# A change to a kernel

A Trainium2 kernel in raw Bass. Each change is traced through the code before it is run; then its result is given, and at the end why.

## The inputs

From the reference program:

~~~python
kernel_name = 'mk_xattn_seq_d4_seqx_r2_4c1af9'
~~~

The reference program's inputs, by name, type and shape:

~~~text
x: float32 [8, 512, 512]
ctx_2048: float32 [8, 512, 1024]
mask_S_fk1: float32 [512]
mask_S_fk0: float32 [512]
L0_xattn_Wq: float32 [512, 1024]
L0_xattn_Wk: float32 [1024, 1024]
L0_xattn_Wv: float32 [1024, 1024]
L0_xattn_Wo: float32 [1024, 512]
L0_xattn_bo: float32 [512]
L0_xattn_token_indices_A: int32 [2]
L0_xattn_token_indices_B: int32 [2]
L1_xattn_wq: float32 [512, 512]
L1_xattn_wk: float32 [1024, 128]
L1_xattn_wv: float32 [1024, 128]
L1_xattn_wo: float32 [512, 512]
L1_xattn_norm_w: float32 [512]
L2_xattn_wq: float32 [512, 512]
L2_xattn_wk: float32 [1024, 128]
L2_xattn_wv: float32 [1024, 128]
L2_xattn_wo: float32 [512, 512]
L2_xattn_norm_w: float32 [512]
L3_xattn_wq: float32 [512, 512]
L3_xattn_wk: float32 [1024, 128]
L3_xattn_wv: float32 [1024, 128]
L3_xattn_wo: float32 [512, 512]
L3_xattn_norm_w: float32 [512]
~~~

## The kernel

This version passes the check below. Parts that the changes do not touch are left out, as marked.

~~~python
from contextlib import ExitStack, contextmanager
import concourse.bass as bass
from concourse import mybir
P = 128
W = 512
F32 = mybir.dt.float32
F32R = mybir.dt.float32r
I32 = mybir.dt.int32
ALU = mybir.AluOpType
ACT = mybir.ActivationFunctionType
AX = mybir.AxisListType
B = 8
C = 512
CT = 1024
S = 512
INNER0 = 1024
INNER = 512
KV = 128
LAYERS = 3
PROJ = INNER0 + LAYERS * KV
KT = S // P
QT = S // P
CK = C // P
EPS = 1e-5
SUPPRESS = 20.0
DMA = 16
SHIFT = 96
# ... lines 28 to 40 stand in the diff
        def sem(n):
            return mem.enter_context(nc.semaphore(f"{name}_{n}"))
        w_hi = sb("w_hi", [P, KC, PROJ], F32R)
# ... lines 44 to 169 stand in the diff
        self.d = head
        self.T = inner // P
        self.H = P // head
        self.shared = shared_kv
        self.PASS = 4 * head // P
        self.NS = self.H // 2 * KT
        self.M = self.H * QT
        self.KHEADS = 1 if shared_kv else self.H
# ... lines 178 to 184 stand in the diff
    scale = d ** -0.5
    UT = T // RING
    PRE = (KT - 1, KT - 2) if has_norm else (KT,)
    SUMS = sum(PRE) - len(PRE)
# ... lines 189 to 191 left out
    PARTS, EARLY = 4, (3 if has_norm else 2)
    SPLIT_AT = T - AHEAD
    XT = CK if has_norm else CK // 2
    XC = CK // XT
# ... lines 196 to 199 left out
    RS = 4 if kind.shared else 1
    RES = 4 if kind.shared else 2
    UR = CK // RES
    with ExitStack() as mem:
        def sb(n, shape, dt):
# ... lines 205 to 216 stand in the diff
        qn_lo = sb("qn_lo", [P, S], F32R)
        a_hi = sb("a_hi", [P, T, S], F32R)
        a_lo = sb("a_lo", [P, T, S], F32R)
        q_ops = sb("q_ops", [P, RING, H, PASS, S], F32R)
        k_ops = sb("k_ops", [P, RING, kind.KHEADS, PASS, S], F32R)
        v = sb("v", [P, KT, P], F32)
        probs = sb("probs", [P, NS, 2, S], F32)
        sums = sb("sums", [P, H // 2, 2, S], F32) if has_norm else probs[:, 0:H // 2]
# ... lines 225 to 247 left out
        ps = mem.enter_context(nc.psum_tensor(f"{name}_ps", [P, 8, W], F32))
        OUTB, DENB = 6, 7
        TURNB, QB = 4, 5
        MAXB = (4, 5, 4, 5, 7, 4, 5, 7, 4, 5, 7, 4, 5, 4, 5, 4) if has_norm else (4, 5, 4, 5, 7, 4, 5, 4)
        SUMB = MAXB[(NS + 1) % M]
        OB = (4, 5, 2, 3)
# ... lines 254 to 258 left out
        rows_set = sem("rows_set")
        w_in = [sem(f"w_in{i}") for i in range(2)]
        nw_in = sem("nw_in")
        w_rounded = sem("w_rounded")
        w_split = sem("w_split")
        x_in_s = sem("x_in")
        x_hi_done = sem("x_hi_done")
        x_split = sem("x_split")
# ... lines 267 to 293 left out
        stored = [sem(f"stored{i}") for i in range(RES)]
# ... lines 295 to 302 left out
        def place(it, t):
# ... lines 304 to 306 left out
        WCH = 2 * T * P * CK // (4 * W)
        HALF = WCH // 2
        def chunk(w, c):
            src = w.rearrange("(k p) n -> p k n", p=P)
            n = src.shape[1] // HALF
            return src[:, (c % HALF) * n:(c % HALF + 1) * n, :]
        def raw_chunk(c, slot):
            n = (CK if c < HALF else T) // HALF
            return w_raw[:, slot, :].rearrange("p (k n) -> p k n", k=n), range((c % HALF) * n, (c % HALF + 1) * n)
# ... lines 316 to 318 left out
        def _(sp):
            def load_k(it, t, n=None):
                s = t % RING
                b, l = (0, 0) if n is None else (n % B, n // B)
                for i, part in enumerate((0, 1, 0)):
                    at = (i * d) % P
                    dst = as_f32(k_ops[at:at + d, s, :, (i * d) // P, :])
                    if kind.shared:
                        src = k_scratch[b, INNER0 // P + l, part][t * d:(t + 1) * d, :]
                        src = src.rearrange("(h p) s -> p h s", h=1)
                    else:
                        src = k_scratch[b, t, part].rearrange("(h p) s -> p h s", h=H)
                    sp.dma_start(dst, src).then_inc(k_in[s], DMA)
            def load_q(it, t):
                s = t % RING
                sp.wait_ge(q_lo, it * T + t + 1)
                for h in range(H):
                    for i, part in enumerate((qn_hi, qn_hi, qn_lo)):
                        at = (i * d) % P
                        sp.dma_start(as_f32(q_ops[at:at + d, s, h, (i * d) // P, :]),
                                     as_f32(part[h * d:(h + 1) * d, :])).then_inc(q_in[s], DMA)
            def load_v(t, n=None):
                b, l = (0, 0) if n is None else (n % B, n // B)
                src = v_scratch[b].rearrange("k p n -> p k n")
                if kind.shared:
                    sp.dma_start(v[:, :, :], src[:, :, bass.ds(INNER0 + l * KV, KV)]).then_inc(v_in, DMA)
                else:
                    sp.dma_start(v[:, :, :], src[:, :, t * P:(t + 1) * P]).then_inc(v_in, DMA)
# ... lines 347 to 354 stand in the diff
                sp.dma_start(bo_cols[:, :], bias["bo"]).then_inc(rows_in, DMA)
                for i, m in enumerate(("mask_a", "mask_b")):
                    sp.dma_start(spare[i:i + 1, 4, :], bias[m].rearrange("(a s) -> a s", a=1)).then_inc(rows_in, DMA)
                for i, m in enumerate(("tok_a", "tok_b")):
                    sp.dma_start(tok_i[:, 2 * i:2 * i + 2], bias[m].rearrange("(a s) -> a s", a=1))\
                        .then_inc(rows_in, DMA)
                for t in range(AHEAD):
                    load_k(0, t)
# ... lines 363 to 369 stand in the diff
                q_rows = as_f32(q_ops[:, :, :, PASS - 1, :]).rearrange("p s h n -> p (s h) n")
                k_rows = as_f32(k_ops[:, :, :, PASS - 1, :]).rearrange("p s h n -> p (s h) n")
                sp.dma_start(q_rows[BIAS:BIAS + 2], spread(b_hi)).then_inc(rows_set, DMA)
                sp.dma_start(q_rows[BIAS + 2:BIAS + 4], spread(b_lo)).then_inc(rows_set, DMA)
# ... lines 374 to 387 stand in the diff
            load_v(0)
            if has_norm:
                sp.wait_ge(x_split, 1)
                sp.wait_ge(sq_step, 1)
                load_x(1, 0)
                sp.wait_ge(w_split, 1)
                sp.dma_start(w_raw[:, 0, :].rearrange("p (k n) -> p k n", k=T), chunk(wo[0], 1))\
                    .then_inc(w_in[0], DMA)
            for t in range(AHEAD):
                load_q(0, t)
            with sp.Fori(0, N) as it:
                nxt = (it + 1) % N
                for t in range(T):
# ... lines 401 to 403 left out
                    if t == LOAD_AT:
                        sp.wait_ge(x_split, (it + 1 + EARLIER) * XC)
                        for i in range(RES):
                            sp.wait_ge(stored[i], 1 + it * (UR * DMA))
                        load_x((it + 1 + EARLIER) % B, 0)
                    if t == 0 and has_norm:
                        with sp.If(it % B == B - 1):
                            sp.wait_ge(w_split, 2 * (it // B) + 2)
                            sp.dma_start(w_raw[:, 0, :].rearrange("p (k n) -> p k n", k=CK),
                                         chunk(wq[nxt // B], 0)).then_inc(w_in[0], DMA)
                            sp.dma_start(nw[:, :], norm_w[nxt // B]).then_inc(nw_in, DMA)
                    if t == LOAD_AT and has_norm:
                        with sp.If(it % B == B - 1):
                            sp.wait_ge(w_split, 2 * (it // B) + 3)
                            sp.dma_start(w_raw[:, 0, :].rearrange("p (k n) -> p k n", k=T),
                                         chunk(wo[nxt // B], 1)).then_inc(w_in[0], DMA)
                    if t == SPLIT_AT:
                        for c in range(1, XC):
                            sp.wait_ge(x_split, (it + 1) * XC + c)
                            load_x(nxt % B, c)
                    if t == T - 1:
                        src = x_in[it % B]
                        sp.wait_ge(added, CK + it * CK)
                        if not has_norm:
                            sp.wait_ge(x_split, (it + 2) * XC)
                        for o in range(RS):
                            sp.dma_start(x_res[:, o, :], src[o * P:(o + 1) * P, :]).then_inc(res_in[o], DMA)
                    if not kind.shared:
                        sp.wait_ge(pv, 1 + (it * T + t + 1) * KT)
# ... lines 433 to 435 left out
                if kind.shared:
                    sp.wait_ge(pv, 1 + (it + 1) * (T * KT))
                    load_v(0, nxt)
                for o in range(CK):
                    sp.wait_ge(added, CK + it * CK + o + 1)
                    sp.dma_start(x_out[it % B][o * P:(o + 1) * P, :], results[:, o % RES, :])\
                        .then_inc(stored[o % RES], DMA)
# ... lines 443 to 447 left out
            for i in range(RES):
                sp.wait_ge(stored[i], 1 + N * UR * DMA)
            sp.wait_ge(x_in_s, (N + 1 + EARLIER) * XC * DMA)
            if has_norm:
                sp.wait_ge(w_in[0], (2 * L + 2) * DMA)
# ... lines 453 to 455 left out
                sp.wait_ge(q_in[t], ring_count(N, t) * (3 * H * DMA))
            sp.wait_ge(v_in, (N + 1 if kind.shared else N * T + 1) * DMA)
        @block.gpsimd
        def _(pool):
# ... lines 460 to 465 stand in the diff
                               pattern=[[-1, P]], channel_multiplier=1).then_inc(consts, 1)
            if not has_norm:
                pool.iota(key_no_i, pattern=[[1, S]], base=0, channel_multiplier=0).then_inc(consts, 1)
                pool.wait_ge(consts, 3)
                pool.memset(as_f32(k_ops[X0:SHIFT, :, :, PASS - 1, :]), 0.0).then_inc(consts, 1)
            def sum_squares(n):
                for k in range(1, CK):
                    pool.wait_ge(sq_step, n * SQ + k)
                    pool.tensor_tensor(sq[:, 0, :], sq[:, 0, :], sq[:, k, :], ALU.add).then_inc(sq_step, 1)
            def sum_probs(it, t):
                for i in range(1, max(PRE)):
                    for hp in (hp for hp in range(H // 2) if i < PRE[hp]):
                        n = i * (H // 2) + hp
                        if n == H // 2 and not has_norm:
                            pool.wait_ge(pv, 1 + (it * T + t) * KT + 1)
# ... lines 481 to 485 left out
            def rest_q(it, t):
                if has_norm:
                    pool.wait_ge(q_hi, it * T + t + 1)
                    pool.tensor_tensor(qn_lo[:, :], qf[:, :], as_f32(qn_hi[:, :]), ALU.subtract).then_inc(q_lo, 1)
# ... lines 490 to 510 left out
        def _(act):
            def round_chunk(c, slot, count, l=0):
                act.wait_ge(w_in[slot], count * DMA)
                raw, ks = raw_chunk(c, slot)
                if c < HALF and has_norm:
                    act.wait_ge(nw_in, (l + 1) * DMA)
                for i, k in enumerate(ks):
                    if c < HALF and has_norm:
                        ins = act.activation(wq_hi[:, k, :], raw[:, i, :], ACT.Copy, scale=nw[:, k:k + 1])
                    else:
                        ins = act.activation((wq_hi if c < HALF else wo_hi)[:, k, :], raw[:, i, :], ACT.Copy)
                ins.then_inc(w_rounded, 1)
            def round_x(n, c):
                act.wait_ge(x_in_s, (n * XC + c + 1) * DMA)
                act.activation(x_hi[:, c * XT:(c + 1) * XT, :], x_raw[:, :, :], ACT.Copy).then_inc(x_hi_done, 1)
            def squares(n):
                act.wait_ge(x_in_s, (n + 1) * DMA)
# ... lines 528 to 531 left out
            def round_q(it, t, first=False):
# ... lines 533 to 539 left out
                if has_norm:
                    act.activation(qn_hi[:, :], qf[:, :], ACT.Copy).then_inc(q_hi, 1)
                else:
                    act.activation(qn_hi[:, :], bank(QB), ACT.Copy, scale=scale).then_inc(q_hi, 1)
            def shift(it, t):
                act.wait_ge(turned, it * T + t + 1)
                for h in range(H):
                    ins = act.activation(q_ops[SHIFT:SHIFT + 1, t % RING, h, PASS - 1, :],
                                         ps[32 * h:32 * h + 1, TURNB, :], ACT.Copy)
                ins.then_inc(shifted, 1)
            def round_output(it, t):
                act.wait_ge(normed, 1 + it * T + t + 1)
                act.activation(a_hi[:, t, :], stage[:, t % 2, :], ACT.Copy).then_inc(o_hi, 1)
            if has_norm:
                round_x(0, 0)
# ... lines 555 to 571 stand in the diff
            with act.Fori(0, N) as it:
                for t in range(T):
                    for s in range(NS):
                        act.wait_ge(scored, 1 + (it * T + t) * NS + s + 1)
                        act.activation(probs[:, s], ps[:, 2 * (s % 2):2 * (s % 2) + 2, :], ACT.Exp)\
                            .then_inc(exped, 1)
                        if t == SPLIT_AT and s in ((3,) if has_norm else (1, 3)):
                            round_x(it + 1, 0 if has_norm else s // 2)
# ... lines 580 to 602 left out
        def _(dve):
            dve.memset(max_cols[:, :], 0.0).then_inc(consts_v, 1)
            dve.memset(ones[:, :], 1.0).then_inc(consts_v, 1)
            dve.memset(as_f32(q_ops[X0:P, :, :, PASS - 1, :]), 0.0).then_inc(consts_v, 1)
            dve.memset(as_f32(k_ops[SHIFT:P, :, :, PASS - 1, :]), 1.0).then_inc(consts_v, 1)
# ... lines 608 to 631 left out
            def rest_chunk(c, slot, count):
                dve.wait_ge(w_rounded, count)
                raw, ks = raw_chunk(c, slot)
                hi, lo = (wq_hi, wq_lo) if c < HALF else (wo_hi, wo_lo)
                for i, k in enumerate(ks):
                    if c < HALF and has_norm:
                        ins = dve.scalar_tensor_tensor(out=lo[:, k, :], in0=raw[:, i, :], scalar=nw[:, k:k + 1],
                                                       in1=as_f32(hi[:, k, :]), op0=ALU.mult, op1=ALU.subtract)
                    else:
                        ins = dve.tensor_tensor(lo[:, k, :], raw[:, i, :], as_f32(hi[:, k, :]), ALU.subtract)
                ins.then_inc(w_split, 1)
# ... lines 643 to 650 left out
            def take_q(it, t, first=False):
# ... lines 652 to 657 left out
                else:
                    dve.wait_ge(q_hi, it * T + t + 1)
                    dve.scalar_tensor_tensor(out=qn_lo[:, :], in0=bank(QB), scalar=scale, in1=as_f32(qn_hi[:, :]),
                                             op0=ALU.mult, op1=ALU.subtract).then_inc(q_lo, 1)
# ... lines 662 to 666 left out
            def split_x(n, c):
                dve.wait_ge(x_hi_done, n * XC + c + 1)
                dve.tensor_tensor(x_lo[:, c * XT:(c + 1) * XT, :], x_raw[:, :, :],
                                  as_f32(x_hi[:, c * XT:(c + 1) * XT, :]), ALU.subtract).then_inc(x_split, 1)
            def reciprocals(it, t, parts):
                n = S // PARTS
                for i in parts:
                    if i == 0:
                        dve.wait_ge(den_done, it * T + t + 1)
                        if not has_norm and t < 2:
                            dve.wait_ge(stored[t], 1 + it * (2 * DMA))
# ... lines 678 to 683 left out
                dve.tensor_tensor(stage[:, t % 2, :], bank(OUTB), stage[:, t % 2, :], ALU.mult).then_inc(normed, 1)
            if has_norm:
                split_x(0, 0)
                rest_chunk(0, 0, 1)
# ... lines 688 to 702 stand in the diff
                for t in range(T):
                    for n in range(M):
                        reduce_max(*place(it, t + 1), n)
                        if has_norm and t == 0 and n == NS:
# ... lines 707 to 736 left out
                for o in range(CK):
                    dve.wait_ge(o_proj, it * CK + o + 1)
                    dve.wait_ge(res_in[o % RS], (it * (CK // RS) + o // RS + 1) * DMA)
# ... lines 740 to 748 left out
        def _(pe):
# ... lines 750 to 753 left out
            def project_q(it, t, tiles=range(CK), first=False):
# ... lines 755 to 760 left out
                for k in tiles:
                    for i, (w, x) in enumerate(((wq_hi, x_hi), (wq_hi, x_lo), (wq_lo, x_hi))):
                        last = pe.matmul(bank(QB), w[:, k, t * P:(t + 1) * P], x[:, k, :],
# ... lines 764 to 766 left out
            def maxima(it, t, n):
# ... lines 768 to 774 left out
                for p in range(PASS):
                    last = pe.matmul(bank(MAXB[n]), q_ops[0:rows(p), s, h, p, q * P:(q + 1) * P],
                                     k_ops[0:rows(p), s, k_head(h), p, :], start=(p == 0), stop=(p == PASS - 1))
                last.then_inc(smax, 1)
            def turn(it, t):
                pe.wait_ge(reduced, (it * T + t + 1) * M)
                for q in range(QT):
                    last = pe.transpose(ps[:, TURNB, q * P:(q + 1) * P], max_cols[:, q:q + P], ident[:, :])
                last.then_inc(turned, 1)
            def scores(it, t, n):
# ... lines 785 to 789 left out
                for j in range(2):
                    h = 2 * hp + j
                    for p in range(PASS):
                        last = pe.matmul(bank(2 * (n % 2) + j), k_ops[:, s, k_head(h), p, kt * P:(kt + 1) * P],
                                         q_ops[:, s, h, p, :], start=(p == 0), stop=(p == PASS - 1))
                last.then_inc(scored, 1)
            def outputs(it, t, kt):
# ... lines 797 to 804 left out
                for h in range(H):
                    c0 = (t if kind.shared else h) * d
                    last = pe.matmul(ps[h * d:(h + 1) * d, OUTB, :], v[:, kt, c0:c0 + d],
                                     probs[:, kt * (H // 2) + h // 2, h % 2, :],
                                     start=(kt == 0), stop=(kt == KT - 1), skip_group_check=True)
                last.then_inc(pv, 1)
            def denominators(it, t):
                pe.wait_ge(summed, (it * T + t + 1) * SUMS)
                for kt in (0, *range(min(PRE), KT)):
                    for h in (h for h in range(H) if kt == 0 or kt >= PRE[h // 2]):
                        rhs = probs[:, kt * (H // 2) + h // 2, h % 2, :] if kt else sums[:, h // 2, h % 2, :]
                        last = pe.matmul(ps[h * d:(h + 1) * d, DENB, :], ones[:, 0:d], rhs, start=(kt == 0),
                                         stop=(kt == KT - 1 or PRE[h // 2] == KT), skip_group_check=True)
                last.then_inc(den_done, 1)
            def project_out(o, tiles):
                for t in tiles:
                    for i, (w, a) in enumerate(((wo_hi, a_hi), (wo_hi, a_lo), (wo_lo, a_hi))):
                        last = pe.matmul(bank(OB[o]), w[:, t, o * P:(o + 1) * P], a[:, t, :],
                                         start=(t == 0 and i == 0), stop=(t == T - 1 and i == 2))
                if T - 1 in tiles:
                    last.then_inc(o_proj, 1)
            pe.wait_ge(consts, 2)
            pe.wait_ge(consts_v, 4)
# ... lines 828 to 840 stand in the diff
                maxima(0, 0, n)
            turn(0, 0)
            with pe.Fori(0, N) as it:
                for t in range(T):
                    for n in range(H // 2):
                        if t == 0 and n == 1:
                            pe.wait_ge(added, CK + it * CK)
                        scores(it, t, n)
                    if t == 0 and H == 2:
                        pe.wait_ge(added, CK + it * CK - 2)
                    for r in range(NS):
# ... lines 852 to 860 left out
                        if t == 0 and r == 0 and H == 2:
                            pe.wait_ge(added, CK + it * CK)
# ... lines 863 to 875 left out
                    if not has_norm:
                        outputs(it, t, KT - 1)
                    else:
                        denominators(it, t)
                    turn(*place(it, t + 1))
                    if has_norm:
                        project_q(*place(it, t + AHEAD))
                    else:
# ... lines 884 to 890 stand in the diff
                pe.wait_ge(bank_q, (it + 1) * T + AHEAD)
                project_out(1, range(T - 1))
                pe.wait_ge(o_lo, (it + 1) * T)
                project_out(0, [T - 1])
                project_out(1, [T - 1])
                pe.wait_ge(exped, (it + 1) * (T * NS))
                for o in range(2, CK):
                    project_out(o, range(T))
# ... lines 899 to 911 stand in the diff
    from concourse.bass_utils import run_bass_kernel_spmd
    own = range(1, LAYERS + 1)
    arrays = {
        "x_t": inputs["x"].transpose(0, 2, 1),
        "ctx_t": inputs["ctx_2048"].transpose(0, 2, 1),
        "wk": np.concatenate([inputs["L0_xattn_Wk"]] + [inputs[f"L{i}_xattn_wk"] for i in own], axis=1),
        "wv": np.concatenate([inputs["L0_xattn_Wv"]] + [inputs[f"L{i}_xattn_wv"] for i in own], axis=1),
        "wq0": inputs["L0_xattn_Wq"][None],
        "wo0": inputs["L0_xattn_Wo"][None],
        "wq": np.stack([inputs[f"L{i}_xattn_wq"] for i in own]),
        "wo": np.stack([inputs[f"L{i}_xattn_wo"] for i in own]),
        "norm_w": np.stack([inputs[f"L{i}_xattn_norm_w"].reshape(CK, P).T for i in own]),
        "bo": inputs["L0_xattn_bo"].reshape(CK, P).T,
        "mask_a": inputs["mask_S_fk1"],
        "mask_b": inputs["mask_S_fk0"],
        "tok_a": inputs["L0_xattn_token_indices_A"],
# ... lines 928 to 934 stand in the diff
    build(nc, aps, out)
    r = run_bass_kernel_spmd(nc, [{f"in_{n}": x for n, x in arrays.items()}], core_ids=[0])
    return np.ascontiguousarray(r.results[0]["out_t"].transpose(0, 2, 1))
~~~

## The check

Each version is built for the chip and then run in the instruction-level simulator with its race detector on. The run must end, and the outputs must be finite and agree with the reference within bounds. A version can fail by a data race, a semaphore race, a deadlock, NaN or inf, wrong values, a read of memory that it has not written, or a refusal by the build. The simulator fills memory that was never written with NaN and refuses most reads of bytes that still belong to an earlier tile.

## Change 1, to the kernel above

~~~diff
--- before.py
+++ after.py
@@ -28,13 +28,20 @@
 BIAS = 64
 def as_f32(ap):
     return ap.bitcast(F32)
-def project_context(nc, name, ctx_t, weights, scratch, is_k):
+def project_contexts(nc, ctx_t, wk, wv, k_scratch, v_scratch, first):
+    name = "cp"
     KC = CT // P
+    NCH = KC // 2
+    KB = PROJ // P
     VP = 3
-    WB = PROJ // P if is_k else KT * VP
-    NCH = KC // 2
-    RAW = 4
+    VB = KT * VP
+    PAIRS = B // 2
     CHUNK_AT = {2 * j + 1: j for j in range(NCH)}
+    FIRST_AT = {(0, 1 + 2 * i): i for i in range(len(first))}
+    RAW = 3
+    START = [("c", 0), ("w", 0), *(("c", j) for j in range(1, NCH)), *(("w", n) for n in range(1, 5))]
+    EARLY = 5
+    LAST_RAW = RAW - 1
     with ExitStack() as mem:
         def sb(n, shape, dt):
             return mem.enter_context(nc.sbuf_tensor(f"{name}_{n}", shape, dt))
@@ -44,126 +51,250 @@
         w_lo = sb("w_lo", [P, KC, PROJ], F32R)
         c_hi = [sb(f"c_hi{i}", [P, KC, S], F32R) for i in range(2)]
         c_lo = [sb(f"c_lo{i}", [P, KC, S], F32R) for i in range(2)]
-        raw = sb("raw", [P, RAW, PROJ], F32)
-        out = [sb(f"out{i}", [P, 2, W], F32R) if is_k else sb(f"out{i}", [P, 1, W], F32) for i in range(2)]
+        raw = [sb(f"raw{i}", [P, 2 * S], F32) for i in range(RAW)]
+        out = [sb(f"out{i}", [P, 2, W], F32R) for i in range(2)]
         ps = mem.enter_context(nc.psum_tensor(f"{name}_ps", [P, 2, W], F32))
         raw_in = [sem(f"raw_in{i}") for i in range(RAW)]
-        hi_done = sem("hi_done")
-        lo_done = sem("lo_done")
-        block_done = sem("block_done")
-        out_hi = sem("out_hi")
-        out_lo = sem("out_lo")
-        stored = [sem(f"stored{i}") for i in range(2)]
-        w_rows = weights.rearrange("(k p) n -> p k n", p=P)
-        taken = out_lo if is_k else out_hi
-        def chunk_view(j):
-            return raw[:, j % RAW, 0:2 * S].rearrange("p (k s) -> p k s", k=2)
+        w_rounded = sem("w_rounded")
+        w_split = sem("w_split")
+        c_rounded = sem("c_rounded")
+        c_split = sem("c_split")
+        f_rounded = sem("f_rounded")
+        f_split = sem("f_split")
+        k_done = sem("k_done")
+        v_done = sem("v_done")
+        k_hi = sem("k_hi")
+        k_taken = sem("k_taken")
+        v_taken = sem("v_taken")
+        k_stored = [sem(f"k_stored{i}") for i in range(2)]
+        v_stored = [sem(f"v_stored{i}") for i in range(2)]
+        def columns(w, n):
+            return w[:, :, n * P:(n + 1) * P]
+        def pair(c, j):
+            return c[:, 2 * j:2 * j + 2, :]
+        def start_place(kind, i):
+            at = START.index((kind, i))
+            return at % RAW, at // RAW + 1
+        def c_place(b, j):
+            if isinstance(b, int) and b == 0:
+                return start_place("c", j)
+            return j % 2, len(START) // RAW + (b - 1) * (NCH // 2) + j // 2 + 1
+        def w_place(n):
+            if n < EARLY:
+                return start_place("w", n)
+            return LAST_RAW, len(START) // RAW + n - EARLY + 1
+        def f_place(i):
+            return LAST_RAW, len(START) // RAW + 2 * KB - EARLY + i + 1
         def width(n):
-            return W if is_k or n % VP < 2 else LAYERS * KV
-        def raw_count(b, j):
-            return b * (DMA * NCH // RAW) + DMA * (KC // RAW + j // RAW + 1)
+            return W if n % VP < 2 else LAYERS * KV
+        def pairs(eng, body):
+            body(0, False)
+            with eng.Fori(1, PAIRS - 1) as bb:
+                body(bb, False)
+            body(PAIRS - 1, True)
+        def weights_behind(bb, par, n, last):
+            if isinstance(bb, int) and bb == 0 and par == 0 and 0 <= n < KB - EARLY:
+                return EARLY + n
+            return KB + n if last and par == 1 and n >= 0 else None
         block = mem.enter_context(nc.Block())
         @block.gpsimd
         def _(pool):
-            for credit in (taken, *stored):
+            for credit in (k_taken, v_taken, *k_stored, *v_stored):
                 pool.sem_inc(credit, 1)
         @block.sync
         def _(sp):
-            def load(b, place, j):
-                sp.wait_ge(lo_done, place * NCH + KC + j + 1 - RAW)
+            def load_w(n):
+                slot, count = w_place(n)
+                src = (wk if n < KB else wv).rearrange("(k p) n -> p k n", p=P)
+                sp.dma_start(raw[slot].rearrange("p (k n) -> p k n", k=KC), columns(src, n % KB))                    .then_inc(raw_in[slot], DMA)
+            def load_c(b, place, j):
+                slot, count = c_place(place, j)
                 src = ctx_t[b].rearrange("(k p) s -> p k s", p=P)
-                sp.dma_start(chunk_view(j), src[:, 2 * j:2 * j + 2, :]).then_inc(raw_in[j % RAW], DMA)
-            for k in range(KC):
-                if k >= RAW:
-                    sp.wait_ge(lo_done, k + 1 - RAW)
-                sp.dma_start(raw[:, k % RAW, :], w_rows[:, k, :]).then_inc(raw_in[k % RAW], DMA)
-            for j in range(NCH):
-                load(0, 0, j)
-            with sp.Fori(0, B // 2) as bb:
+                sp.dma_start(raw[slot].rearrange("p (k s) -> p k s", k=2), pair(src, j)).then_inc(raw_in[slot], DMA)
+            for at, (kind, i) in enumerate(START):
+                if at >= RAW:
+                    before, j = START[at - RAW]
+                    sp.wait_ge(c_split if before == "c" else w_split, j + 1)
+                if kind == "c":
+                    load_c(0, 0, i)
+                else:
+                    load_w(i)
+            def load_c_behind(b, place, j):
+                sp.wait_ge(w_split, EARLY)
+                sp.wait_ge(c_split, place * NCH + j - 1)
+                load_c(b, place, j)
+            def keys(bb, last):
                 for par in range(2):
                     b = bb * 2 + par
-                    for n in range(WB):
-                        m = par * WB + n
-                        sp.wait_ge(taken, 1 + b * WB + n + 1)
-                        if is_k:
-                            dst = scratch[b, n].rearrange("c p s -> p c s")
-                        else:
-                            dst = scratch[b, n // VP][:, (n % VP) * W:(n % VP) * W + width(n)]\
-                                .rearrange("p (c s) -> p c s", c=1)
-                        src = out[m % 2][:, :, 0:width(n)]
-                        sp.dma_start(dst, as_f32(src) if is_k else src).then_inc(stored[m % 2], DMA)
+                    for n in range(KB):
+                        m = par * KB + n
+                        sp.wait_ge(k_taken, 1 + b * KB + n + 1)
+                        sp.dma_start(k_scratch[b, n].rearrange("c p s -> p c s"), as_f32(out[m % 2][:, :, :]))\
+                            .then_inc(k_stored[m % 2], DMA)
                         if n in CHUNK_AT:
-                            load((b + 1) % B, b + 1, CHUNK_AT[n])
+                            load_c_behind(0 if last and par == 1 else b + 1, b + 1, CHUNK_AT[n])
+                        w = weights_behind(bb, par, n, last)
+                        if w is not None:
+                            sp.wait_ge(w_split, w)
+                            load_w(w)
+            def values(bb, last):
+                for par in range(2):
+                    b = bb * 2 + par
+                    for n in range(VB):
+                        w = width(n)
+                        sp.wait_ge(v_taken, 1 + b * VB + n + 1)
+                        sp.dma_start(v_scratch[b, n // VP][:, (n % VP) * W:(n % VP) * W + w],
+                                     as_f32(out[n % 2][:, 0, 0:w])).then_inc(v_stored[n % 2], DMA)
+                        if n in CHUNK_AT and not (last and par == 1):
+                            load_c_behind(b + 1, B + b + 1, CHUNK_AT[n])
+                        if last and (par, n) in FIRST_AT:
+                            i = FIRST_AT[par, n]
+                            slot, count = f_place(i)
+                            sp.wait_ge(f_split if i else w_split, i if i else 2 * KB)
+                            src, hi, lo = first[i]
+                            sp.dma_start(raw[slot].rearrange("p (k s) -> p k s", k=hi.shape[1]), src)                                .then_inc(raw_in[slot], DMA)
+            pairs(sp, keys)
+            pairs(sp, values)
             for i in range(2):
-                sp.wait_ge(stored[i], 1 + DMA * WB * B // 2)
+                sp.wait_ge(k_stored[i], 1 + DMA * KB * PAIRS)
+                sp.wait_ge(v_stored[i], 1 + DMA * VB * PAIRS)
         @block.scalar
         def _(act):
-            def round_chunk(place, par, j):
-                act.wait_ge(raw_in[j % RAW], raw_count(place, j))
-                act.activation(c_hi[par][:, 2 * j:2 * j + 2, :], chunk_view(j), ACT.Copy).then_inc(hi_done, 1)
-            for k in range(KC):
-                act.wait_ge(raw_in[k % RAW], DMA * (k // RAW + 1))
-                act.activation(w_hi[:, k, :], raw[:, k % RAW, :], ACT.Copy).then_inc(hi_done, 1)
-            for j in range(NCH):
-                round_chunk(0, 0, j)
-            with act.Fori(0, B // 2) as bb:
+            def round_w(n):
+                slot, count = w_place(n)
+                act.wait_ge(raw_in[slot], count * DMA)
+                act.activation(columns(w_hi, n % KB), raw[slot].rearrange("p (k n) -> p k n", k=KC), ACT.Copy)                    .then_inc(w_rounded, 1)
+            def round_c(place, par, j):
+                slot, count = c_place(place, j)
+                act.wait_ge(raw_in[slot], count * DMA)
+                act.activation(pair(c_hi[par], j), raw[slot].rearrange("p (k s) -> p k s", k=2), ACT.Copy)                    .then_inc(c_rounded, 1)
+            for kind, i in START:
+                if kind == "c":
+                    round_c(0, 0, i)
+                else:
+                    round_w(i)
+            def keys(bb, last):
                 for par in range(2):
                     b = bb * 2 + par
-                    for n in range(WB):
-                        m = par * WB + n
+                    for n in range(KB):
+                        m = par * KB + n
+                        act.wait_ge(k_done, b * KB + n + 1)
+                        act.wait_ge(k_stored[m % 2], 1 + bb * (DMA * KB) + DMA * (m // 2))
+                        act.activation(out[m % 2][:, 0, :], ps[:, m % 2, :], ACT.Copy).then_inc(k_hi, 1)
+                        w = weights_behind(bb, par, n - 1, last)
+                        if w is not None:
+                            round_w(w)
+                        if n in CHUNK_AT:
+                            round_c(b + 1, 1 - par, CHUNK_AT[n])
+            def values(bb, last):
+                for par in range(2):
+                    b = bb * 2 + par
+                    for n in range(VB):
                         w = width(n)
-                        act.wait_ge(block_done, b * WB + n + 1)
-                        act.wait_ge(stored[m % 2], 1 + bb * (DMA * WB) + DMA * (m // 2))
-                        act.activation(out[m % 2][:, 0, 0:w], ps[:, m % 2, 0:w], ACT.Copy).then_inc(out_hi, 1)
-                        if n in CHUNK_AT:
-                            round_chunk(b + 1, 1 - par, CHUNK_AT[n])
+                        act.wait_ge(v_done, b * VB + n + 1)
+                        act.wait_ge(v_stored[n % 2], 1 + bb * (DMA * VB) + DMA * ((par * VB + n) // 2))
+                        act.activation(out[n % 2][:, 0, 0:w], ps[:, n % 2, 0:w], ACT.Copy).then_inc(v_taken, 1)
+                        if n in CHUNK_AT and not (last and par == 1):
+                            round_c(B + b + 1, 1 - par, CHUNK_AT[n])
+                        if last and (par, n - 1) in FIRST_AT:
+                            i = FIRST_AT[par, n - 1]
+                            slot, count = f_place(i)
+                            src, hi, lo = first[i]
+                            act.wait_ge(raw_in[slot], count * DMA)
+                            act.activation(hi, raw[slot].rearrange("p (k s) -> p k s", k=hi.shape[1]), ACT.Copy)                                .then_inc(f_rounded, 1)
+            pairs(act, keys)
+            round_w(2 * KB - 1)
+            for i in range(2):
+                act.wait_ge(k_stored[i], 1 + DMA * KB * PAIRS)
+            pairs(act, values)
         @block.vector
         def _(dve):
-            def rest_chunk(place, par, j):
-                dve.wait_ge(hi_done, place * NCH + KC + j + 1)
-                dve.tensor_tensor(c_lo[par][:, 2 * j:2 * j + 2, :], chunk_view(j),
-                                  as_f32(c_hi[par][:, 2 * j:2 * j + 2, :]), ALU.subtract).then_inc(lo_done, 1)
-            for k in range(KC):
-                dve.wait_ge(hi_done, k + 1)
-                dve.tensor_tensor(w_lo[:, k, :], raw[:, k % RAW, :], as_f32(w_hi[:, k, :]), ALU.subtract)\
-                    .then_inc(lo_done, 1)
-            for j in range(NCH):
-                rest_chunk(0, 0, j)
-            with dve.Fori(0, B // 2) as bb:
+            def rest_w(n):
+                slot, count = w_place(n)
+                dve.wait_ge(w_rounded, n + 1)
+                dve.tensor_tensor(columns(w_lo, n % KB), raw[slot].rearrange("p (k n) -> p k n", k=KC),
+                                  as_f32(columns(w_hi, n % KB)), ALU.subtract).then_inc(w_split, 1)
+            def rest_c(place, par, j):
+                slot, count = c_place(place, j)
+                dve.wait_ge(c_rounded, place * NCH + j + 1)
+                dve.tensor_tensor(pair(c_lo[par], j), raw[slot].rearrange("p (k s) -> p k s", k=2),
+                                  as_f32(pair(c_hi[par], j)), ALU.subtract).then_inc(c_split, 1)
+            for kind, i in START:
+                if kind == "c":
+                    rest_c(0, 0, i)
+                else:
+                    rest_w(i)
+            def keys(bb, last):
                 for par in range(2):
                     b = bb * 2 + par
-                    for n in range(WB):
-                        m = par * WB + n
-                        if is_k:
-                            dve.wait_ge(out_hi, b * WB + n + 1)
-                            dve.tensor_tensor(out[m % 2][:, 1, :], ps[:, m % 2, :], as_f32(out[m % 2][:, 0, :]),
-                                              ALU.subtract).then_inc(out_lo, 1)
+                    for n in range(KB):
+                        m = par * KB + n
+                        dve.wait_ge(k_hi, b * KB + n + 1)
+                        dve.tensor_tensor(out[m % 2][:, 1, :], ps[:, m % 2, :], as_f32(out[m % 2][:, 0, :]),
+                                          ALU.subtract).then_inc(k_taken, 1)
+                        w = weights_behind(bb, par, n - 1, last)
+                        if w is not None:
+                            rest_w(w)
                         if n in CHUNK_AT:
-                            rest_chunk(b + 1, 1 - par, CHUNK_AT[n])
+                            rest_c(b + 1, 1 - par, CHUNK_AT[n])
+            def values(bb, last):
+                for par in range(2):
+                    b = bb * 2 + par
+                    for n in range(VB):
+                        if n in CHUNK_AT and not (last and par == 1):
+                            rest_c(B + b + 1, 1 - par, CHUNK_AT[n])
+                        if last and (par, n - 1) in FIRST_AT:
+                            i = FIRST_AT[par, n - 1]
+                            slot, count = f_place(i)
+                            src, hi, lo = first[i]
+                            dve.wait_ge(f_rounded, i + 1)
+                            dve.tensor_tensor(lo, raw[slot].rearrange("p (k s) -> p k s", k=hi.shape[1]), as_f32(hi),
+                                              ALU.subtract).then_inc(f_split, 1)
+            pairs(dve, keys)
+            rest_w(2 * KB - 1)
+            pairs(dve, values)
         @block.tensor
         def _(pe):
-            with pe.Fori(0, B // 2) as bb:
+            def keys(bb, last):
                 for par in range(2):
                     b = bb * 2 + par
-                    pe.wait_ge(lo_done, (b + 1) * NCH + KC)
-                    for n in range(WB):
-                        m = par * WB + n
+                    for n in range(KB):
+                        m = par * KB + n
                         if par == 0 and n < 2:
-                            pe.wait_ge(taken, 1 + b * WB)
+                            pe.wait_ge(k_taken, 1 + b * KB)
                         else:
-                            pe.wait_ge(taken, 1 + b * WB + n - 1)
+                            pe.wait_ge(k_taken, 1 + b * KB + n - 1)
                         for k in range(KC):
-                            if is_k:
-                                pairs = [(w, c[par][:, k, :]) for w, c in ((w_hi, c_hi), (w_hi, c_lo), (w_lo, c_hi))]
-                                pairs = [(w[:, k, n * P:(n + 1) * P], c) for w, c in pairs]
-                            else:
-                                t, c0 = n // VP, (n % VP) * W
-                                pairs = [(c[par][:, k, t * P:(t + 1) * P], w[:, k, c0:c0 + width(n)])
-                                         for c, w in ((c_hi, w_hi), (c_hi, w_lo), (c_lo, w_hi))]
-                            for i, (stationary, moving) in enumerate(pairs):
-                                last = pe.matmul(ps[:, m % 2, 0:width(n)], stationary, moving,
+                            if n == 0 and k % 2 == 0:
+                                pe.wait_ge(c_split, b * NCH + k // 2 + 1)
+                            if k == 0:
+                                pe.wait_ge(w_split, n + 1)
+                            for i, (w, c) in enumerate(((w_hi, c_hi), (w_hi, c_lo), (w_lo, c_hi))):
+                                done = pe.matmul(ps[:, m % 2, :], w[:, k, n * P:(n + 1) * P], c[par][:, k, :],
                                                  start=(k == 0 and i == 0), stop=(k == KC - 1 and i == 2))
-                        last.then_inc(block_done, 1)
+                        done.then_inc(k_done, 1)
+            def values(bb, last):
+                for par in range(2):
+                    b = bb * 2 + par
+                    for n in range(VB):
+                        w, t, c0 = width(n), n // VP, (n % VP) * W
+                        if par == 0 and n < 2:
+                            pe.wait_ge(v_taken, 1 + b * VB)
+                        else:
+                            pe.wait_ge(v_taken, 1 + b * VB + n - 1)
+                        if n < VP:
+                            pe.wait_ge(w_split, KB + (c0 + w) // P)
+                        for k in range(KC):
+                            if n == 0 and k % 2 == 0:
+                                pe.wait_ge(c_split, (B + b) * NCH + k // 2 + 1)
+                            for i, (c, v) in enumerate(((c_hi, w_hi), (c_hi, w_lo), (c_lo, w_hi))):
+                                done = pe.matmul(ps[:, n % 2, 0:w], c[par][:, k, t * P:(t + 1) * P],
+                                                 v[:, k, c0:c0 + w],
+                                                 start=(k == 0 and i == 0), stop=(k == KC - 1 and i == 2))
+                        done.then_inc(v_done, 1)
+            pairs(pe, keys)
+            pe.wait_ge(k_taken, 1 + B * KB)
+            pairs(pe, values)
 class Kind:
     def __init__(self, layers, inner, head, shared_kv):
         self.layers = layers
@@ -178,7 +309,8 @@
         assert self.M == 2 * self.NS and self.T % RING == 0
 RING = 4
 AHEAD = 3
-def attention_layers(nc, name, kind, x_in, x_out, k_scratch, v_scratch, wq, wo, norm_w=None, bias=None):
+def attention_layers(nc, name, kind, x_in, x_out, k_scratch, v_scratch, wq, wo, shared, norm_w=None,
+                     bias=None):
     L, d, T, H, NS, M, PASS = kind.layers, kind.d, kind.T, kind.H, kind.NS, kind.M, kind.PASS
     N = L * B
     has_norm = norm_w is not None
@@ -205,12 +337,10 @@
             return mem.enter_context(nc.sbuf_tensor(f"{name}_{n}", shape, dt))
         def sem(n):
             return mem.enter_context(nc.semaphore(f"{name}_{n}"))
-        wq_hi = sb("wq_hi", [P, CK, T * P], F32R)
-        wq_lo = sb("wq_lo", [P, CK, T * P], F32R)
+        wq_hi, wq_lo = (w[:, :, 0:T * P] for w in shared["wq"])
         wo_hi = sb("wo_hi", [P, T, C], F32R)
         wo_lo = sb("wo_lo", [P, T, C], F32R)
-        x_hi = sb("x_hi", [P, CK, S], F32R)
-        x_lo = sb("x_lo", [P, CK, S], F32R)
+        x_hi, x_lo = shared["x"]
         x_raw = sb("x_raw", [P, XT, S], F32)
         x_res = sb("x_res", [P, RS, S], F32) if has_norm else x_raw[:, 1:2, :]
         qn_hi = sb("qn_hi", [P, S], F32R)
@@ -347,8 +477,8 @@
             def load_x(b, c):
                 src = x_in[b].rearrange("(k p) s -> p k s", p=P)[:, c * XT:(c + 1) * XT, :]
                 sp.dma_start(x_raw[:, :, :], src).then_inc(x_in_s, DMA)
-            load_x(0, 0)
             if has_norm:
+                load_x(0, 0)
                 sp.dma_start(nw[:, :], norm_w[0]).then_inc(nw_in, DMA)
                 sp.dma_start(w_raw[:, 0, :].rearrange("p (k n) -> p k n", k=CK), chunk(wq[0], 0)).then_inc(w_in[0], DMA)
             else:
@@ -363,7 +493,7 @@
                 sp.wait_ge(bias_rows, 6)
                 sp.wait_ge(consts_v, 4)
                 sp.wait_ge(consts, 4)
-                sp.dma_start(raw_chunk(0, 0)[0], chunk(wq[0], 0)).then_inc(w_in[0], DMA)
+                sp.dma_start(raw_chunk(HALF, 0)[0], chunk(wo[0], HALF)).then_inc(w_in[0], DMA)
                 def spread(row):
                     n = row.shape[0]
                     return as_f32(row).rearrange("r (a s) -> r a s", a=1).broadcast_to((n, RING * H, S))
@@ -374,14 +504,8 @@
                 for i in range(4):
                     sp.dma_start(k_rows[BIAS + i:BIAS + i + 1], spread(ind[i % 2])).then_inc(rows_set, DMA)
                 sp.wait_ge(rows_set, 6 * DMA)
-                for c in range(1, WCH):
-                    if c >= 2:
-                        sp.wait_ge(w_split, c - 1)
-                    if 2 <= c <= XC:
-                        sp.wait_ge(x_split, c - 1)
-                        load_x(0, c - 1)
-                    dst, ks = raw_chunk(c, c % 2)
-                    sp.dma_start(dst, chunk((wq if c < HALF else wo)[0], c)).then_inc(w_in[c % 2], DMA)
+                for c in range(1, HALF):
+                    sp.dma_start(raw_chunk(HALF + c, c)[0], chunk(wo[0], HALF + c)).then_inc(w_in[c], DMA)
             if has_norm:
                 for t in range(AHEAD):
                     load_k(0, t)
@@ -460,6 +584,10 @@
             for credit in (scored, pv, normed, *stored):
                 pool.sem_inc(credit, 1)
             pool.sem_inc(added, CK)
+            if not has_norm:
+                pool.sem_inc(x_in_s, XC * DMA)
+                pool.sem_inc(x_hi_done, XC)
+                pool.sem_inc(x_split, XC)
             pool.memset(ident[:, :], 0.0).then_inc(consts, 1)
             pool.wait_ge(consts, 1)
             pool.affine_select(out=ident[:, :], in_=ident[:, :], compare_op=ALU.not_equal, fill=1.0, base=0,
@@ -555,17 +683,12 @@
                 squares(0)
                 round_chunk(0, 0, 1)
                 inv_rms(0)
-            else:
-                for c in range(HALF):
-                    round_chunk(c, c % 2, c // 2 + 1)
-                    if c < XC:
-                        round_x(0, c)
             for t in range(AHEAD - LATE):
                 round_q(0, t, first=(t == 0))
-                if not has_norm and HALF + t < WCH:
-                    round_chunk(HALF + t, (HALF + t) % 2, (HALF + t) // 2 + 1)
             if not has_norm:
-                act.wait_ge(w_split, WCH)
+                for c in range(HALF):
+                    round_chunk(HALF + c, c, 1)
+                act.wait_ge(w_split, HALF)
             shift(0, 0)
             if has_norm:
                 squares(1)
@@ -688,15 +811,11 @@
                 mean_square(0)
                 for i in range(PARTS):
                     invert_mean_square(0, i)
-            else:
-                for c in range(HALF):
-                    rest_chunk(c, c % 2, c + 1)
-                    if c < XC:
-                        split_x(0, c)
             for t in range(AHEAD):
                 take_q(0, t, first=(t == 0))
-                if not has_norm and HALF + t < WCH:
-                    rest_chunk(HALF + t, (HALF + t) % 2, HALF + t + 1)
+            if not has_norm:
+                for c in range(HALF):
+                    rest_chunk(HALF + c, c, c + 1)
             for n in range(M):
                 reduce_max(0, 0, n)
             with dve.Fori(0, N) as it:
@@ -828,13 +947,12 @@
             if has_norm:
                 sum_squares(0)
                 pe.wait_ge(w_split, 1)
-            else:
-                pe.wait_ge(w_split, HALF)
-                pe.wait_ge(rows_set, 6 * DMA)
             for t in range(AHEAD):
                 if t > 0:
                     pe.wait_ge(bank_q, t)
                 project_q(0, t, first=(t == 0))
+            if not has_norm:
+                pe.wait_ge(rows_set, 6 * DMA)
             for n in range(M):
                 if n == 1:
                     pe.wait_ge(bank_q, AHEAD)
@@ -884,7 +1002,10 @@
                         project_q(*place(it, t + AHEAD), tiles=range(CK - 1))
                         denominators(it, t)
                         project_q(*place(it, t + AHEAD), tiles=range(CK - 1, CK))
-                pe.wait_ge(w_split, WCH * (it // B + 1))
+                if has_norm:
+                    pe.wait_ge(w_split, WCH * (it // B + 1))
+                else:
+                    pe.wait_ge(w_split, HALF)
                 pe.wait_ge(o_lo, (it + 1) * T - 1)
                 pe.wait_ge(shifted, (it + 1) * T + 1)
                 project_out(0, range(T - 1))
@@ -899,13 +1020,20 @@
 def build(nc, a, out):
     k_scratch = nc.dram_tensor("k_scratch", (B, PROJ // P, 2, P, S), F32, kind="Internal").ap()
     v_scratch = nc.dram_tensor("v_scratch", (B, KT, P, PROJ), F32, kind="Internal").ap()
-    project_context(nc, "kp", a["ctx_t"], a["wk"], k_scratch, True)
-    project_context(nc, "vp", a["ctx_t"], a["wv"], v_scratch, False)
     bias = dict(bo=a["bo"], mask_a=a["mask_a"], mask_b=a["mask_b"], tok_a=a["tok_a"], tok_b=a["tok_b"])
-    attention_layers(nc, "a0", Kind(1, INNER0, 64, False), a["x_t"], out, k_scratch, v_scratch,
-                     a["wq0"], a["wo0"], bias=bias)
-    attention_layers(nc, "a1", Kind(LAYERS, INNER, 32, True), out, out, k_scratch, v_scratch,
-                     a["wq"], a["wo"], norm_w=a["norm_w"])
+    with ExitStack() as mem:
+        def halves(n, shape):
+            return [mem.enter_context(nc.sbuf_tensor(f"{n}_{part}", shape, F32R)) for part in ("hi", "lo")]
+        shared = dict(wq=halves("wq", [P, CK, INNER0]), x=halves("x", [P, CK, S]))
+        x_rows = a["x_t"][0].rearrange("(k p) s -> p k s", p=P)
+        wq_rows = a["wq0"][0].rearrange("(k p) n -> p k n", p=P)
+        first = [(x_rows[:, 2 * i:2 * i + 2, :], *(x[:, 2 * i:2 * i + 2, :] for x in shared["x"])) for i in range(2)]
+        first += [(wq_rows[:, k:k + 1, :], *(w[:, k:k + 1, :] for w in shared["wq"])) for k in range(CK)]
+        project_contexts(nc, a["ctx_t"], a["wk"], a["wv"], k_scratch, v_scratch, first)
+        attention_layers(nc, "a0", Kind(1, INNER0, 64, False), a["x_t"], out, k_scratch, v_scratch,
+                         a["wq0"], a["wo0"], shared, bias=bias)
+        attention_layers(nc, "a1", Kind(LAYERS, INNER, 32, True), out, out, k_scratch, v_scratch,
+                         a["wq"], a["wo"], shared, norm_w=a["norm_w"])
 def kernel(**inputs):
     import numpy as np
     import concourse.bacc as bacc
@@ -928,7 +1056,7 @@
         "tok_b": inputs["L0_xattn_token_indices_B"],
     }
     arrays = {n: np.ascontiguousarray(x) for n, x in arrays.items()}
-    nc = bacc.Bacc("TRN2", target_bir_lowering=False, num_devices=1)
+    nc = bacc.Bacc("TRN2", target_bir_lowering=False, num_devices=1, dynamic_dma_scratch_size=1024)
     aps = {n: nc.dram_tensor(f"in_{n}", x.shape, mybir.dt.from_np(x.dtype), kind="ExternalInput").ap()
            for n, x in arrays.items()}
     out = nc.dram_tensor("out_t", (B, C, S), F32, kind="ExternalOutput").ap()
~~~

### Trace

1. The diff in order.
 - `project_context` (run twice) becomes `project_contexts`: one `w_hi`/`w_lo`, three raw slots, F32R `out[2]`, PSUM banks 0 and 1, and new semaphores `w_*`, `c_*`, `f_*`, `k_*`, `v_*`.
 - `attention_layers` takes `shared`: `wq_hi/lo` and `x_hi/lo` become views.
 - In a0 the loads, roundings and splits of x batch 0 and wq are removed. Credits go on `x_in_s`, `x_hi_done`, `x_split`. `w_in`/`w_split` now count only the two wo chunks.
 - PE waits on `w_split` change.
 - `build` allocates `shared` and the list `first`.
 - `dynamic_dma_scratch_size=1024`.

2. Constants: PROJ = 1408, KC = 8, NCH = 4, KB = 11, VB = 12, PAIRS = 4. `CHUNK_AT` = {1:0, 3:1, 5:2, 7:3}. START has 9 entries: c0 w0 c1 c2 c3 w1 w2 w3 w4. `first` has 2 + CK = 6 entries, so `FIRST_AT` = {(0,1):0, (0,3):1, (0,5):2, (0,7):3, (0,9):4, (0,11):5}.

3. Space in the projection, per partition: shared 32768 + 16384 = 49152; w 90112; c 65536; raw 12288; out 8192. The total is 225280 bytes. 224 KiB is 229376; less 1024 of scratch, 228352. It fits with 3072 bytes left, provided nothing else is reserved.

4. Do raw slots and counts agree? START places: w2 is slot 0 count 3, w3 is slot 1 count 3, w4 is slot 2 count 3. Place 1, j=0 gives slot 0, count 4; w5 gives slot 2, count 4; w21 gives count 20; `f_place(0)` gives 21. Each continues the previous count. `load_c_behind` waits `c_split >= place*4 + j - 1`, which covers the same slot's user two chunks earlier; `w_split >= 5` covers w2 and w3. Each w load waits for the preceding w to be split. These close.

5. Do the keys deadlock? At bb=0, par=0, n=1, sp loads c chunk 0, waits `w_split >= 6`, then loads w6. DVE at n=1 splits w5, which act rounds at n=1 from the load sp made at n=0. PE at n=6 needs w6, split at DVE n=2. At the last pair, par=1, sp loads w11+n after block n is taken; act rounds it at n+1 after `k_done` for block n+1, so PE has finished the old columns n. w21 is handled by `round_w(2 * KB - 1)` and `rest_w(2 * KB - 1)` after the loop. No cycle and no overwrite of live weights.

6. Context double buffer: at n=1 act has waited for `k_done` of blocks 0 and 1 of batch b, so every read of batch b-1 in `c_hi[1-par]` is over. Place 8 reloads batch 0 for the values, and PE waits `c_split >= (B+b)*4 + k//2 + 1`. Middle trip bb=2, par=0, b=4: act for m=0 waits `k_stored[0] >= 1 + 2*176`, exactly 22 earlier stores. The values use 192 per pair, 12 stores per slot. PSUM: block n waits for block n-2 taken, the same bank; PE waits for all keys before the first value block. These close.

7. Value precision: `out` was F32 for the values and is now F32R, and act writes it without `as_f32`. If that write rounds, v loses the low part that was kept before. The reference bounds are not printed, so this is a possible wrong value, not a settled one.

8. Does every member of `first` get loaded, rounded and split? sp tests `(par, n) in FIRST_AT`: at bb=3, par=0 it loads i=0 at n=1, and so on to i=4 at n=9, i=5 at n=11. Act and DVE test `(par, n - 1) in FIRST_AT`, with `for n in range(VB)`, n = 0..11. i=0 is done at n=2, i=4 at n=10. i=5 would need par=0, n=12, which does not exist. The next trip is par=1, n=0, giving (1,-1), not a key.
 - Is there a tail call, as for weight 21? Act ends with `pairs(act, values)`; DVE ends with `pairs(dve, values)`. There is none.
 - sp does not hang: for i=5 it waits `f_split >= 5`, met by i=0..4.

9. What is i=5? `first += [(wq_rows[:, k:k + 1, :], ...) for k in range(CK)]` makes i = 2..5 the rows k = 0..3, so i=5 is wq row block k=3. `shared["wq"]` hi and lo at `[:, 3, :]` are never written in the projection. Does a0 write them? Its wq `round_chunk`/`rest_chunk` calls are removed; only `HALF + c` chunks, into `wo_hi`/`wo_lo`, remain. These shared tensors were allocated first and stay allocated, so no older tensor's bytes stand there.

10. Who reads them? `project_q(0, 0, first=True)` runs `for k in tiles` over `range(CK)` and multiplies `w[:, k, t*P:(t+1)*P]` with w = `wq_hi`, `wq_hi`, `wq_lo`, so k=3 is read. Never-written SBUF holds NaN; the accumulation into `bank(QB)` becomes NaN, then `qn_hi`, the scores and the outputs. Nothing on this path waits for a sixth `f_split`, so it is no hang.

11. The same omission leaves the last DMA into raw slot 2 with no waiter: sp's final waits cover only `k_stored` and `v_stored`. By step 3's order, raw slot 2 starts at byte 212992. a0 has the same total as before, when it fitted under 212992, so it should not reach those bytes. a1 grows by 16384 and may, but later than the NaN. Whether the release of `raw_in[2]` clears it and is judged unordered with that DMA is not printed, so a semaphore race is only possible.

12. The remaining a0 counts: x credits give XC = 2 trips, matching the removed initial loads; wo uses `w_in[c]` once each for c = 0, 1, and `w_split` reaches HALF = 2, which PE and act wait for. These close.

13. Ranking: the missing sixth round and split is certain on every schedule and poisons the first query projection. The unwaited DMA and the F32R rounding of v are only possible. The forecast is failure through NaN from the never-written wq rows, which might equally be reported as an unwritten read.

Verdict before the run: it produces NaN or inf (chance of passing: 4 in 100).

### Result

The version read memory that it had not written, or went out of bounds.

~~~text
RuntimeError: Attempt to read data for sbuf tensor wq_hi (id: 6) accessed memory that's uninitialized
~~~

## Trying a fix

Steps 8 to 10 found it: the `wq_hi` of the message is the shared tensor whose block k=3 is entry i=5, keyed (0, 11). Its round needs n=12. Even keys put every load one block earlier, so all six rounds and splits fall at n=1 to n=11.

~~~diff
--- before.py
+++ after.py
@@ -38,5 +38,5 @@
     PAIRS = B // 2
     CHUNK_AT = {2 * j + 1: j for j in range(NCH)}
-    FIRST_AT = {(0, 1 + 2 * i): i for i in range(len(first))}
+    FIRST_AT = {(0, 2 * i): i for i in range(len(first))}
     RAW = 3
     START = [("c", 0), ("w", 0), *(("c", j) for j in range(1, NCH)), *(("w", n) for n in range(1, 5))]
~~~

Loads come at n = 0, 2, ..., 10 and their rounds and splits at n = 1, 3, ..., 11. Raw slot 2 counts stay 21 to 26, and the load at n = 10 waits for a fifth split made at n = 9. The context loads use slots 0 and 1, so no cycle arises, and the last DMA gains its waiter. The F32R rounding of v and a0's left-out waits remain the risk. Chance of passing: 77 in 100.

The patched version passed the check.

The run confirms that all six members of `first` are now rounded and split; the patched version was not run on a chip. The patch cures the fault, since the missing weights are really produced. It gives up no part of the change: loads and their consumers each move one block earlier. A round and a split of the last member after `pairs(act, values)` and `pairs(dve, values)` would be another place to mend.

## Why change 1 failed

The message applies a rule of the check: a matmul's read of SBUF bytes that the run has not written is refused. Here no schedule writes them. Before the change, the attention prologue itself rounded and split every wq chunk, in its loops over `range(HALF)`, so each row block had a writer. A chip would be harmed too (not run): by the code it would multiply leftover bytes as weights.

The trace in hindsight. Steps 8 and 9 decided the case, and both hold. Step 10's "the accumulation into `bank(QB)` becomes NaN" was overtaken, and with it the verdict's "it produces NaN or inf": the message stops the run at the read itself, as step 13 allowed. Step 4's "Each w load waits for the preceding w to be split" holds only from w5 on: in `START`, w1 to w4 wait for the earlier user of their raw slot (c1, c2, c3 and w1), and the step's conclusion stands. Step 7's rounding doubt is settled for this check, since the patched version keeps the F32R `out` and passes. Step 11's unwaited DMA is absent there: ScalarE now waits for it at n = 11. Whether it raced in the failing version was not shown, because that run stopped earlier.

To carry over. When one engine loads an entry at trip n and others consume it one trip later, by the key `n - 1`, in the same bounded loop, check that the last scheduled entry still has a consuming trip or a call after the loop.
